# A change to a kernel

A Trainium2 kernel in raw Bass. Each change is traced through the code before it is run; then its result is given, and at the end why.

## The inputs

The reference program's inputs, by name, type and shape:

~~~text
x: float32 [16, 64, 256]
ctx_1024: float32 [16, 1601, 256]
L0_xattn_Wq: float32 [256, 256]
L0_xattn_bq: float32 [256]
L0_xattn_Wk: float32 [256, 256]
L0_xattn_bk: float32 [256]
L0_xattn_Wv: float32 [256, 256]
L0_xattn_bv: float32 [256]
L0_xattn_Wo: float32 [256, 256]
L0_xattn_bo: float32 [256]
L0_xattn_w1: float32 [64, 3]
L0_xattn_b1: float32 [64]
L0_xattn_w2: float32 [64, 64]
L0_xattn_b2: float32 [64]
L0_xattn_w3: float32 [1, 64]
L0_xattn_b3: float32 [1]
L0_attn_ln_g: float32 [256]
L0_attn_ln_b: float32 [256]
L0_attn_mix_w: float32 [256, 1, 3]
L0_attn_mix_b: float32 [256]
L0_attn_Wi: float32 [256, 256]
L0_attn_bi: float32 [256]
L0_attn_Wsin: float32 [256, 64]
L0_attn_bsin: float32 [64]
L0_attn_Wd: float32 [256, 64]
L0_attn_bd: float32 [64]
L0_attn_Wsel: float32 [256, 64]
L0_attn_bsel: float32 [64]
L0_attn_Wso: float32 [64, 256]
L0_attn_bso: float32 [256]
L0_attn_Wg: float32 [256, 256]
L0_attn_bg: float32 [256]
L0_attn_Wout: float32 [256, 256]
L0_attn_bout: float32 [256]
L0_ffn_w_gate: float32 [704, 256]
L0_ffn_w_up: float32 [704, 256]
L0_ffn_w_down: float32 [256, 704]
~~~

## The kernel

This version passes the check below. Parts that the changes do not touch are left out, as marked.

~~~python
from contextlib import ExitStack
import concourse.bass as bass
from concourse import mybir
ALU = mybir.AluOpType
ACT = mybir.ActivationFunctionType
AX = mybir.AxisListType
F32 = mybir.dt.float32
F32R = mybir.dt.float32r
I32 = mybir.dt.int32
P = 128
B = 16
SQ = 64
D = 256
DB = D // P
NTOK = B * SQ
TILES = NTOK // P
H = 16
HD = D // H
SK = 1601
NPAIR = H // 2
PPB = NPAIR // DB
QT4 = H // 4
RT = P // PPB
CH = [(0, 400), (400, 400), (800, 400), (1200, 401)]
NCH = len(CH)
CW = max(w for _, w in CH)
KTILES = (SK + P - 1) // P
KLAST = SK - (KTILES - 1) * P
KEVEN = KLAST + KLAST % 2
GW = 4 * P
S1U = NCH * NPAIR
VU = (KTILES + 1) // 2
S2U = VU * PPB
DH = 64
SD = 64
FF = 704
FT = (FF + P - 1) // P
FLAST = FF - (FT - 1) * P
FC = FF // 2
QB = 16
EPS = 1e-5
NPR = 5
VR = D + D // 2
NKF = 2
LOG_T_MAX = 2.302585092994046
LOG_T_MIN = -LOG_T_MAX
STEPS = S1U
HALF = P // 2
def before(u):
    return (u - 3, 0) if u >= 3 else ((S1U - 3, S1U - 2, S1U - 1)[(u + 1) % 3], 1)
def unit1(u):
    return u // NPAIR, S1_P[u]
PJ_PLAN = [(1, ("k", 4, 0)), (5, ("v", 4, 0)), (7, ("k", 5, 0)), (9, ("v", 5, 0)), (11, ("k", 6, 0)),
           (12, ("v", 6, 0)), (13, ("m",)), (17, ("k", 0, 1)), (19, ("v", 0, 1)), (21, ("k", 1, 1)), (23, ("v", 1, 1)),
           (25, ("k", 2, 1)), (27, ("v", 2, 1)), (29, ("k", 3, 1)), (31, ("v", 3, 1))]
N_M = sum(w[0] == "m" for _, w in PJ_PLAN)
N_OLD = sum(w[0] != "m" and w[-1] == 0 for _, w in PJ_PLAN)
N_NEW = len(PJ_PLAN) - N_M - N_OLD
CTX_AT = {1: (5, 0), 9: (6, 0), 11: (0, 1), 15: (1, 1), 20: (2, 1), 24: (3, 1), 28: (4, 1)}
UNTIL = [(lo + w - 1) // (2 * P) for lo, w in CH]
S2_IDLE = (36, 37)
S2_AT = [s for s in range(14, 14 + S2U + 2) if s not in S2_IDLE]
S1_P = [0, 1, 2, 3, 6, 7, 4, 5, 2, 3, 0, 1, 4, 5, 6, 7] + 2 * list(range(NPAIR))
STATS_AT = [1, 3, 8, 10]
MLP_AT = {5: 0, 6: 1, 7: 2}
N_MLP = len(MLP_AT)
W_AT, GELU_AT, C_AT = 2, 5, 9
FIN_AT = [14, 15]
QUERIES_AT = 22
COL = {}
for _n, _w in [("bq", 2), ("bk", 2), ("bv", 2), ("b1", 1), ("b2", 1), ("b3", 1), ("ln_g", 2), ("ln_b", 2),
               ("mix_w", 6), ("mix_b", 2), ("bi", 2), ("bsin", 1), ("bd", 1), ("bsel", 1), ("bso", 2), ("bg", 2)]:
    COL[_n] = sum(w for _, w in COL.values()), _w
NCOL = sum(w for _, w in COL.values())
NCST = 4
QN, QN_HEAD = 10, 6
WQ_CALLS = 6
WT_USES = 9
TL_USES = 15
NCONST, NLATE = 5 + 2 + 16, 8
SC_DIFF, SC_SUMS, SC_VAR, SC_CLIP, SC_N = 2, 7, 15, 16, 22
FIN_PV, FIN_RCP, FIN_N = 4, 6, 8
SETUP_KV = 6 * DB
SETUP_HALVES = SETUP_KV + 4
SETUP_MV = SETUP_LN = SETUP_HALVES + 2 * TILES
SETUP_ALL = SETUP_LN + TILES + DB + 3 + 3
WQ_SLOT = {0: {6: 0, 12: 1, 18: 2, 24: 3}, 1: {10: 4, 16: 5}}
W_SLOT = {1: {12: 0, 14: 1, 16: 2, 18: 3, 21: 4, 24: 5}, 2: {12: 6, 14: 7, 16: 8}}
T_AT = {"wo": 20, "h_t": 26, "state": 29, "u": 31, "g": 33, "y": 42, "out": 44, "x_t": 51, "gate0": 53, "up0": 55,
        "gate1": 57, "up1": 60, "h_t0": 75, "h_t1": 77, "down": 78}
LN_AT = [22, 24, 46]
X1_AT, Z_AT = 25, 43
QUANT_AT = {LN_AT[2] + 1: (0, range(0, 4), range(0, 5)), LN_AT[2] + 2: (0, range(5, 7), range(5, 10)),
            T_AT["up1"] + 2: (1, range(0, 2), range(0, 2)), T_AT["up1"] + 3: (1, range(2, 4), range(2, 5)),
            68: (1, range(5, 7), range(5, 10))}
QUANT_POOL_AT = {LN_AT[2] + 1: (0, range(4, 5)), LN_AT[2] + 2: (0, range(7, 10)), T_AT["up1"] + 3: (1, range(4, 5)),
                 68: (1, range(7, 10))}
TD_STEPS = ["x1a", "bn2", "ag2", "xin", "bn3", "ag3", "h0", "c1g0", "c1g1", "c2g0", "c2g1", "c3g0", "c3g1", "dec",
            "dec2", "drive", "selh", "zero", "scan", "ss", "gg", "y0", "y1", "x2a", "bn4", "ag4", "xn4", "gate0", "up0",
            "gate1", "up1", "outs"]
TD = {n: i for i, n in enumerate(TD_STEPS)}
TD_N = len(TD_STEPS)
TA_STEPS = ["ht0", "ht1", "xst", "dec", "sel", "u0", "u1", "g0", "g1", "xq", "th0", "th1", "hq0", "hq1"]
TA = {n: i for i, n in enumerate(TA_STEPS)}
TA_N = len(TA_STEPS)
TG_STEPS = ["xt", "var2", "rstd2", "var3", "rstd3", "x1", "base", "zm", "zt", "var4", "rstd4"]
TG = {n: i for i, n in enumerate(TG_STEPS)}
TG_N = len(TG_STEPS)
class Slot:
    def __init__(self, it, r, b=None, back=0):
        self.it, self.r, self.b, self.back = it, r, b, back
        self.first = 1 if b is None else 0
        self.par = r % 2
        self.tail = b is None or 3 <= b <= B + 2
        self.last = None
        if back == 0 and r == 1 and (b is None or 5 <= b <= B + 3):
            self.last = Slot(it, r, b, 1)
    def lin(self, k, c=0):
        return self.it * (2 * k) + (2 * k * self.first + k * self.r + c)
    def tile(self, k, c=0):
        return self.it * k + (c - k + k * self.first - k * self.back)
    def prev(self):
        if self.b is None:
            return Slot(self.it, self.r - 1)
        return Slot((self.b - 2) // 2, 1 + (self.b - 2) % 2, self.b - 1)
    def unit(self, step, lag):
        return (self, step - lag) if step >= lag else (self.prev(), STEPS + step - lag)
    def second(self, step, lag):
        at, s = (step - lag, self)
        if at < S2_AT[0]:
            at, s = STEPS + at, self.prev()
        return s, (S2_AT.index(at) if at in S2_AT else S2U)
    def td(self, name):
        return self.tile(TD_N, 1 if name is None else TD[name] + 2)
    def ta(self, name):
        return self.tile(TA_N, TA[name] + 1)
    def tg(self, name):
        return self.tile(TG_N, TG[name] + 1)
    def quant_alone(self):
        return self.b is not None and self.b >= B + 2
    def tl(self, use):
        return self.tile(TL_USES, use + 1)
    def qc(self, call):
        return self.tile(2 * QN, QN * (WQ_CALLS + call + 1))
    def q32(self, off):
        return self.it * 128 + 128 * ((self.r + off) // 2 + 1 + self.first)
    def context_at(self, step):
        return step in CTX_AT and self.has(*((-1, B - 2) if CTX_AT[step][1] else (0, B - 1)))
    def place(self, w, off):
        return (self.par + off + w) % NKF
    def has(self, lo, hi):
        return self.b is None or lo <= self.b <= hi
    def pj(self, n):
        if self.b is None:
            return self.lin(N_M + N_OLD + N_NEW, N_NEW + N_OLD + N_NEW - (N_M + N_OLD + N_NEW) + n)
        full = N_M + N_OLD + N_NEW
        if self.b == -1:
            return n
        if self.b == 0:
            return N_NEW + n
        if self.b <= B - 1:
            return N_NEW + N_OLD + N_NEW + full * (self.b - 1) + n
        return N_NEW + N_OLD + N_NEW + full * (B - 2) + N_M + N_OLD + n
    def after(self, what):
        return next(use + 1 for _, use, w in self.plan() if w == what)
    def plan(self):
        got = []
        for step, what in PJ_PLAN:
            if what[0] == "m":
                ok = self.has(1, B)
            elif what[-1] == 0:
                ok = self.has(0, B - 1)
            else:
                ok = self.has(-1, B - 2)
            if ok:
                got.append((step, self.pj(len(got)), what))
        return got
def need(eng, sem, value):
    if isinstance(value, int) and value <= 0:
        return
    eng.wait_ge(sem, value)
def run(eng, slot):
    for b in (-1, 0, 1, 2, 3, 4):
        slot(Slot((b - 1) // 2, 1 + (b - 1) % 2, b))
    with eng.bass.Fori(1, B // 2 - 2, engines=(eng.engine,), hint_back_edge=True) as it:
        slot(Slot(it, 1))
        slot(Slot(it, 2))
    for b in range(B - 1, B + 4):
        slot(Slot((b - 1) // 2, 1 + (b - 1) % 2, b))
def build(nc, t, q_dram, out):
    ctx = ExitStack()
    with ctx:
        def sb(name, shape, dt=F32):
            return ctx.enter_context(nc.sbuf_tensor(name, shape, dt))
        def ps(name):
            return ctx.enter_context(nc.psum_tensor(name, [P, 512], F32))
        def sem(name):
            return ctx.enter_context(nc.semaphore(name))
        ident = sb("ident", [P, P])
        blockmask = sb("blockmask", [P, 4])
        cst = sb("cst", [P, NCST])
        cols = sb("cols", [P, NCOL])
        bvs = sb("bvs", [P, DB, DB])
        bvp = sb("bvp", [P, DB])
        hmask = sb("hmask", [P, DB, H])
        halves = sb("halves", [P, 8])
        wo = sb("wo", [P, DB, D])
        wkv = sb("wkv", [P, 2, 2, DB, D], F32R)
        w1m = sb("w1m", [P, 3, DH])
        fm = sb("fm", [P, 3, 2, NPAIR])
        w2s = sb("w2s", [DH, P])
        w3b = sb("w3b", [DH, P])
        wi, wg2, wout = (sb(n, [P, DB, D]) for n in ("wi", "wg2", "wout"))
        wst = sb("wst", [P, 3, DB, SD])
        wso = sb("wso", [SD, D])
        late = sb("late", [P, 2 * FT * D + DB * FF])
        gate_raw, up_raw = (late[:, FT * D * i:FT * D * (i + 1)].rearrange("p (a b) -> p a b", b=D) for i in range(2))
        qt = late[:, 0:DB * NTOK].rearrange("p (a b) -> p a b", b=NTOK)
        down_raw = late[:, 2 * FT * D:2 * FT * D + DB * FF].rearrange("p (a b) -> p a b", b=FF)
        gate_t, up_t = (sb(n, [P, DB, FF]) for n in ("gate_t", "up_t"))
        down_t = sb("down_t", [P, FT, D])
        stage = sb("stage", [P, VU, DB, 2 * P])
        cr = sb("cr", [P, NKF, 2, DB, 2 * P], F32R)
        kt = [sb(f"kt{i}", [P, DB, SK + 2]) for i in range(2)]
        vt = [sb(f"vt{i}", [P, KTILES * VR]) for i in range(2)]
        xs = xn = vt[1][:, 0:TILES * D].rearrange("p (a b) -> p a b", b=D)
        xnt = kt[1][:, :, 0:NTOK]
        def vblocks(i):
            return vt[i][:, :].rearrange("p (k n) -> p k n", n=3 * HD)
        def vhead(i, k, m, g, r, j):
            at = VR * k + 3 * HD * (4 * g + 2 * (r // 2) + j) + HD * (r % 2)
            return vt[i][0:m, at:at + 2 * HD]
        qbd = [sb(f"qbd{i}", [P, DB, P]) for i in range(2)]
        q2bd = [sb(f"q2bd{i}", [P, DB, P]) for i in range(2)]
        sx = sb("sx", [P, DB, P])
        shrow = sb("shrow", [P, DB, P], F32R)
        ones_r = sb("ones_r", [P, P], F32R)
        ering = sb("ering", [P, 3, CW])
        pring = sb("pring", [P, NPR, GW])
        wk, wv = (pring[:, i, :].rearrange("p (a b) -> p a b", b=D) for i in range(2))
        wq = pring[:, 2, :].rearrange("p (a b) -> p a b", b=D)
        w1b = pring[:, 3, 0:3 * DH].rearrange("p (a b) -> p a b", b=DH)
        idle = sb("idle", [P, 1])
        ksum = sb("ksum", [P, DB, 2 * P + 1])
        negm = [sb(f"negm{i}", [P, NPAIR, NCH]) for i in range(2)]
        est = sb("est", [P, NPAIR, NCH, 6])
        feat = [sb(f"feat{i}", [P, 4, NPAIR]) for i in range(2)]
        st = sb("st", [P, 3, NPAIR, NCH])
        es = sb("es", [P, 2, NPAIR, NCH, 2])
        r8 = sb("r8", [P, 5, NPAIR])
        hm = sb("hm", [P, DB, H])
        hid = sb("hid", [DH, 2, H])
        lt = sb("lt", [P, 3, H])
        ccol = sb("ccol", [P, DB])
        fin = sb("fin", [P, 3, DB, SQ])
        attnt = sb("attnt", [P, DB, P])
        bns = sb("bns", [P, 8, 6])
        mv = sb("mv", [P, 8, 2])
        rstd = sb("rstd", [P, 8])
        powh = sb("powh", [P, 8])
        epst = sb("epst", [P, 8])
        taken = [0]
        def part(n):
            taken[0] += n
            return late[:, taken[0] - n:taken[0]]
# ... lines 266 to 311 left out
        def col(name, k=0, n=P):
            return cols[0:n, COL[name][0] + k:COL[name][0] + k + 1]
# ... lines 314 to 318 left out
            def wide(x):
                return x.unsqueeze(2).to_broadcast([P, nb, QB])
# ... lines 321 to 345 left out
        def blocks16(v):
            return v.rearrange("p (a b) -> p a b", b=QB)
        def hidden_rows(call):
            v = (xn4, hb)[call]
            return blocks16(v[:, :]), v.shape[1] // QB
        def weight_rows(call):
            if call < 4:
                v = (gate_raw, up_raw)[call // 2][:, 3 * (call % 2):3 * (call % 2) + 3, :].rearrange("p a b -> p (a b)")
            else:
                v = down_raw[:, call - 4, :]
            return blocks16(v), v.shape[1] // QB, QN * call
        block = ctx.enter_context(nc.Block())
        def bank_of(s, what):
            return tlp if s.b == -1 and what[0] == "v" else pjp
        def span(start, size):
            return slice(start, start + size) if isinstance(start, int) else bass.ds(start, size)
        @block.sync
        def _(sp):
            def rowblocks(name):
                return t[name].rearrange("(c p) n -> p c n", p=P)
            def load_context(w, batch):
                lo = 2 * P * w
                n = min(2 * P, SK - lo)
                sp.dma_start(stage[:, w, :, 0:n], t["ctx"][batch, :, lo:lo + n]
                             .rearrange("a (c p) k -> p (a c) k", p=P)).then_inc(ctx_in[w], 16)
# ... lines 371 to 398 left out
            def load_queries(par, start):
                src = q_dram[:, span(start, SQ)].rearrange("(g r d) n -> r d g n", g=DB, d=HD)
                for r in range(2 * PPB):
                    i = r % 2
                    sp.dma_start(qbd[par][HD * r:HD * r + HD, :, SQ * i:SQ * i + SQ], src[r, :, :, :]
                                 ).then_inc(q_in[par], 16)
            sp.wait_ge(q_zero, 1)
            load_queries(0, 0)
            def slot(s):
                if s.tail and s.r == 1:
# ... lines 409 to 411 left out
                    sp.dma_start(xt[:, :], t["x"][span(s.tile(P), P), :]).then_inc(xt_in, 16)
# ... lines 413 to 421 left out
                if s.last:
                    need(sp, td, s.last.td("outs"))
                    sp.dma_start(out[span(s.last.tile(P), P), :], outs[:, :]).then_inc(out_done, 16)
# ... lines 425 to 437 left out
        def _(pe):
# ... lines 439 to 508 left out
            def scores(s, u):
# ... lines 510 to 512 left out
                if u == 0:
                    need(pe, q_in[s.par], s.q32(0))
                if u == (NCH - 1) * NPAIR:
                    need(pe, ks_ready, s.lin(1, 1))
                was, back = before(u)
# ... lines 518 to 522 left out
            def unit2(v):
                k = 2 * (v // PPB)
                return k, (S1_P[S2_AT[v] % STEPS] + 2) % PPB, [min(P, SK - P * (k + i)) for i in range(min(2, KTILES - k))]
            def scores2(s, units):
                for v in units:
# ... lines 528 to 589 left out
                def blocks(w, rhs):
                    for g in range(DB):
                        for d in range(DB):
                            last = nc.tensor.matmul(tlp[:, P * g:P * g + P], w[:, d, P * g:P * g + P], rhs[:, d, :],
                                                    start=(d == 0), stop=(d == DB - 1))
                    return last
# ... lines 596 to 742 left out
            def gelu(s, n):
                need(act, mlp_full, s.lin(N_MLP, n + 1 - N_MLP))
                nc.scalar.activation(hid[:, n, :], tlp[0:DH, 0:H], ACT.Gelu,
                                     bias=col("b1" if n == 0 else "b2", 0, DH)).then_inc(mlp_free, 1)
            def split_context(s, w, off):
                need(act, ctx_in[w], s.lin(16, 16 * off + 16))
                if w < NKF:
                    need(act, pj_full, s.after(("v", VU + w - NKF, 0)) if s.has(0, B) else 0)
                elif ("v", w - NKF, off) in [what for _, _, what in s.plan()]:
                    need(act, pj_full, s.after(("v", w - NKF, off)))
                else:
                    need(act, pj_full, s.prev().after(("v", w - NKF, 1)))
                n = 2 * P if w < VU - 1 else KEVEN
                nc.scalar.activation(cr[:, s.place(w, off), 0, :, 0:n], stage[:, w, :, 0:n],
                                     ACT.Identity).then_inc(ctx_hi, 1)
            def exp1(s, u):
                c, p = unit1(u)
                w = CH[c][1]
                need(act, s1_max, s.lin(S1U, u + 1))
                was, back = before(u)
                need(act, s1_sum, s.lin(S1U, was + 1 - S1U * back))
                nc.scalar.activation(ering[:, u % 3, 0:w], s1p[u % 3][:, 0:w], ACT.Exp,
                                     bias=negm[s.par][:, p, c:c + 1]).then_inc(s1_exp, 1)
            def exp2(s, v):
                k = v // PPB
                m, n = (P, GW) if k < VU - 1 else (KLAST, GW // 2)
                need(act, s2_full, s.lin(S2U, v + 1 - S2U))
                last = v - NPR if v >= NPR else S2U - 1 - (S2U - 1 - v) % NPR - S2U
                need(act, pv_done, s.lin(S2U, last + 1 - S2U))
                nc.scalar.activation(pring[0:m, v % NPR, 0:n], s2p[v % 2][0:m, 0:n], ACT.Exp).then_inc(s2_exp, 1)
# ... lines 773 to 863 left out
        def _(pool):
# ... lines 865 to 871 left out
            def divide(s):
                need(pool, fin_c, s.lin(FIN_N, FIN_RCP - 2 * FIN_N))
                nc.gpsimd.tensor_tensor(fin[:, 1, :, :], fin[:, 1, :, :], fin[:, 2, :, :], ALU.mult).then_inc(fin_c, 1)
                need(pool, fin_c, s.lin(FIN_N, FIN_RCP + 1 - 2 * FIN_N))
                bv = bvp[:, :].unsqueeze(2).to_broadcast([P, DB, SQ])
                nc.gpsimd.tensor_tensor(attnt[:, :, SQ * s.par:SQ * s.par + SQ], fin[:, 1, :, :], bv,
                                        ALU.add).then_inc(fin_c, 1)
            def tail(s, pos):
                if pos == 0:
                    need(pool, xt_in, s.tile(16, 16))
# ... lines 882 to 899 left out
                if pos in QUANT_POOL_AT and not s.quant_alone():
                    call, ops = QUANT_POOL_AT[pos]
                    quantize(pool, nc.gpsimd, *hidden_rows(call), s.tile(2 * QN, QN * (WQ_CALLS + call)), ops)
            def key_sums(s, use, what):
                _, w, off = what
                m = 2 * P if w < VU - 1 else KLAST
                k = kt[(s.par + off) % 2]
                was = k[:, :, 0:m] if w == 1 else ksum[:, :, 0:m]
                need(pool, pj_free, use + 1)
                need(pool, ks_part, s.lin(VU - 1, (VU - 1) * off + w - 1))
                if w == 1:
                    need(pool, ks_ready, s.lin(1, off))
                nc.gpsimd.tensor_tensor(ksum[:, :, 0:m], was, k[:, :, 2 * P * w:2 * P * w + m],
                                        ALU.add).then_inc(ks_part, 1)
# ... lines 914 to 938 left out
        def _(dve):
            class Chain:
                def __init__(self, sem_, base):
                    self.sem, self.base, self.n = sem_, base, 0
                def __call__(self, ins, wait=True):
                    ins.then_inc(self.sem, 1)
                    self.n += 1
                    if wait:
                        dve.wait_ge(self.sem, self.base + self.n)
# ... lines 948 to 999 left out
            def weights(call):
                if call == 0:
                    dve.wait_ge(late_in, 16 * NLATE)
                else:
                    dve.wait_ge(qc, QN * call)
                quantize(dve, nc.vector, *weight_rows(call), range(QN_HEAD))
            def maxima(s, u):
                ch, p = unit1(u)
                w = CH[ch][1]
                need(dve, s1_full, s.lin(S1U, u + 1))
                if ch == NCH - 1:
                    nc.vector.tensor_copy(feat[s.par][:, 0:2, p], s1p[u % 3][:, w:w + 2])
                nc.vector.tensor_reduce(negm[s.par][:, p, ch:ch + 1], s1p[u % 3][:, 0:w], AX.X, ALU.max,
                                        negate=True).then_inc(s1_max, 1)
            def sums(s, u):
                ch, p = unit1(u)
                need(dve, s1_exp, s.lin(S1U, u + 1))
                nc.vector.bn_stats(est[:, p, ch, :], ering[:, u % 3, 0:CH[ch][1]]).then_inc(s1_sum, 1)
            def statistics(s, part):
# ... lines 1019 to 1021 left out
                def wide(x):
                    return x.unsqueeze(2).to_broadcast([P, NPAIR, NCH])
                if part == 0:
                    c = Chain(sc, s.lin(SC_N, -SC_N))
# ... lines 1026 to 1034 left out
                    c(nc.vector.tensor_tensor(
                        fm[:, 0:2, :, :], f[:, 0:2, :].unsqueeze(2).to_broadcast([P, 2, 2, NPAIR]),
                        cst[:, 0:2].unsqueeze(1).unsqueeze(3).to_broadcast([P, 2, 2, NPAIR]), ALU.mult))
                    assert c.n == SC_SUMS
                elif part == 1:
# ... lines 1040 to 1044 left out
                    c(nc.vector.tensor_tensor(both, both, st[:, 1:3, :, :].rearrange("p a b c -> p (a b c)").unsqueeze(2)
                                              .to_broadcast([P, 2 * NPAIR * NCH, 2]), ALU.mult))
                    c(nc.vector.tensor_reduce(r8[:, 0:2, :], es[:, :, :, :, :].rearrange("p a b c d -> p a b (c d)"),
                                              AX.X, ALU.add))
# ... lines 1049 to 1064 left out
                elif part == 3:
# ... lines 1066 to 1068 left out
                    c(nc.vector.tensor_tensor(hm[:, :, :], it_.unsqueeze(1).to_broadcast([P, DB, H]),
                                              hmask[:, :, :],
                                              ALU.mult), False)
                    c(nc.vector.tensor_scalar(r8[:, 0, :], lt[:, 2, 0:NPAIR], cst[:, 0:1], None, ALU.mult))
                    c(nc.vector.tensor_reduce(ccol[:, :], hm[:, :, :], AX.X, ALU.add), False)
                    c(nc.vector.scalar_tensor_tensor(out=r8[:, 1, :], in0=lt[:, 2, NPAIR:H], scalar=cst[:, 1:2],
                                                     in1=r8[:, 0, :], op0=ALU.mult, op1=ALU.add))
                    c(nc.vector.scalar_tensor_tensor(
# ... lines 1077 to 1083 left out
            def key_column(s, what):
                need(dve, ks_part, s.lin(VU - 1, (VU - 1) * (what[-1] + 1)))
                nc.vector.tensor_reduce(kt[(s.par + what[-1]) % 2][:, :, SK], ksum[:, :, :], AX.X,
                                        ALU.add).then_inc(ks_ready, 1)
# ... lines 1088 to 1101 left out
            def divide(s):
                c = Chain(fin_c, s.lin(FIN_N, FIN_PV - 2 * FIN_N))
                c(nc.vector.stream_shuffle(fin[:, 2, :, :], fin[:, 0, :, :], [(r + HD) % 32 for r in range(32)]))
                c(nc.vector.reciprocal(fin[:, 2, :, :], fin[:, 2, :, :]), False)
                assert FIN_PV + c.n == FIN_RCP
            def tail(s, pos, now):
                def chain(first):
                    return Chain(td, s.tile(TD_N, TD[first] + 1))
# ... lines 1110 to 1125 left out
                elif pos == LN_AT[1] + 1:
                    need(dve, tg, s.tg("rstd3"))
                    need(dve, td, s.td("ag3"))
                    need(dve, out_done, s.tile(16, 16))
# ... lines 1130 to 1201 left out
                if pos in QUANT_AT:
# ... lines 1203 to 1207 left out
                    quantize(dve, nc.vector, *hidden_rows(call), s.tile(2 * QN, QN * (WQ_CALLS + call)), ops)
# ... lines 1209 to 1238 left out
def kernel(**inputs):
# ... lines 1240 to 1244 left out
    t = {n: nc.dram_tensor(f"in_{n}", a.shape, mybir.dt.from_np(a.dtype), kind="ExternalInput").ap()
         for n, a in arrays.items()}
    q_dram = nc.dram_tensor("q_dram", (D, NTOK), F32, kind="Internal").ap()
    out = nc.dram_tensor("out_y", (NTOK, D), F32, kind="ExternalOutput").ap()
# ... lines 1249 to 1251 left out
def layout(inputs, np):
    v = {n: np.asarray(a) for n, a in inputs.items()}
    x_, a_ = "L0_xattn_", "L0_attn_"
    def c(a):
        return np.ascontiguousarray(a)
    def column(a):
        a = a.reshape(-1)
        if a.size == 1:
            return np.broadcast_to(a.reshape(1, 1), (P, 1))
        if a.size < P:
            return np.concatenate([a, np.zeros(P - a.size, a.dtype)]).reshape(P, 1)
        return a.reshape(-1, P).T
# ... lines 1264 to 1267 left out
    p = np.arange(P)
    head = np.zeros((P, QT4, 2, NPAIR), np.float32)
    for g in range(QT4):
        for j in range(2):
# ... lines 1272 to 1294 left out
~~~

## The check

Each version is built for the chip and then run in the instruction-level simulator with its race detector on. The run must end, and the outputs must be finite and agree with the reference within bounds. A version can fail by a data race, a semaphore race, a deadlock, NaN or inf, wrong values, a read of memory that it has not written, or a refusal by the build. The simulator fills memory that was never written with NaN and refuses most reads of bytes that still belong to an earlier tile.

## Change 1, to the kernel above

~~~diff
--- before.py
+++ after.py
@@ -50,7 +50,7 @@
     return (u - 3, 0) if u >= 3 else ((S1U - 3, S1U - 2, S1U - 1)[(u + 1) % 3], 1)
 def unit1(u):
     return u // NPAIR, S1_P[u]
-PJ_PLAN = [(1, ("k", 4, 0)), (5, ("v", 4, 0)), (7, ("k", 5, 0)), (9, ("v", 5, 0)), (11, ("k", 6, 0)),
+PJ_PLAN = [(1, ("k", 4, 0)), (3, ("v", 4, 0)), (5, ("k", 5, 0)), (9, ("v", 5, 0)), (11, ("k", 6, 0)),
            (12, ("v", 6, 0)), (13, ("m",)), (17, ("k", 0, 1)), (19, ("v", 0, 1)), (21, ("k", 1, 1)), (23, ("v", 1, 1)),
            (25, ("k", 2, 1)), (27, ("v", 2, 1)), (29, ("k", 3, 1)), (31, ("v", 3, 1))]
 N_M = sum(w[0] == "m" for _, w in PJ_PLAN)
@@ -58,9 +58,9 @@
 N_NEW = len(PJ_PLAN) - N_M - N_OLD
 CTX_AT = {1: (5, 0), 9: (6, 0), 11: (0, 1), 15: (1, 1), 20: (2, 1), 24: (3, 1), 28: (4, 1)}
 UNTIL = [(lo + w - 1) // (2 * P) for lo, w in CH]
-S2_IDLE = (36, 37)
+S2_IDLE = (38, 39)
 S2_AT = [s for s in range(14, 14 + S2U + 2) if s not in S2_IDLE]
-S1_P = [0, 1, 2, 3, 6, 7, 4, 5, 2, 3, 0, 1, 4, 5, 6, 7] + 2 * list(range(NPAIR))
+S1_P = [0, 1, 2, 3, 4, 5, 6, 7, 2, 3, 0, 1, 4, 5, 6, 7] + 2 * list(range(NPAIR))
 STATS_AT = [1, 3, 8, 10]
 MLP_AT = {5: 0, 6: 1, 7: 2}
 N_MLP = len(MLP_AT)
~~~

### Trace

1. The diff, hunk by hunk.
   - `PJ_PLAN`: `("v",4,0)` moves from step 5 to 3, and `("k",5,0)` from 7 to 5. Touched: `pjp`, `kt`, `vt`, `cr`, `ksum`, `pj_full`, `pj_free`, `ctx_lo`, `ks_part`.
   - `S2_IDLE`: (36,37) becomes (38,39), which changes `S2_AT`. Touched: `s2p`, `pring`, `s2_full`, `s2_exp`, `pv_done`.
   - `S1_P`: chunk 0 becomes 0..7. Touched: `negm`, `est`, `qbd` row tiles, and `unit2`.

2. Does the list order in `PJ_PLAN` change? It stays k4, v4, k5, v5, k6, v6, m, and so on. `plan()` numbers uses by `self.pj(len(got))`, so every `after(...)` value is unchanged. N_M=1, N_OLD=6 and N_NEW=8 are also unchanged. The steps 1, 3, 5, 9, 11 remain ascending. No semaphore threshold visible through `after` moves.

3. Is `S2_AT` still the right length? S2U = 7*4 = 28. `range(14, 44)` has 30 entries and two are removed, leaving 14..37 and 40..43, which is 24+4 = 28. `second` returns S2U at steps 6 and 7 (38, 39) as the no-unit marker, where it previously did so at 4 and 5.

4. Does `unit2` still cover each pair once per key block? It uses `(S1_P[S2_AT[v] % STEPS] + 2) % PPB` with PPB=4.
   - v=0..3, steps 14..17: pairs 6,7,0,1 give 0,1,2,3.
   - v=16..19, steps 30,31,32,33: pairs 6,7,0,1 give 0,1,2,3.
   - v=20..23, steps 34..37, indices 2..5: pairs 2,3,4,5 give 0,1,2,3. The old steps 34,35,38,39 read 2,3 and then old indices 6,7 = 4,5, the same result.
   - v=24..27, steps 40..43, indices 8..11: pairs 2,3,0,1 give 0,1,2,3.
   The middle groups, 18..29, read 2,3,4,5 / 6,7,0,1 / 2,3,4,5, all giving 0..3. The map from v to head is identical to before. Had only one of the two lists changed, v=22,23 would have repeated or used another order; together they match.

5. Does `S1_P` still visit each (chunk, pair) once? Chunk 0 is 0..7, chunk 1 is 2,3,0,1,4,5,6,7, and chunks 2 and 3 are 0..7. Each is a permutation. `maxima`, `exp1` and `sums` all use `unit1(u)` or the same `S1_P[u]`, so `negm[...,p,c]` and `est[:,p,ch,:]` agree in the printed lines. `sums` now writes pairs 4,5 before 6,7; `sums` and `statistics` run on the DVE, and a reader of the previous batch's `est` would already have to precede pairs 0..3, whose place is the same.

6. `kt` reuse: does k5 overwrite keys that the second pass still reads? Key block 5 belongs to v=20..23, now at global steps 34..37; k5 is at 32+5 = 37. The other blocks line up likewise: block 0 at 14..17 with k0 at 17, and block 4 at 30..33 with k4 at 33. Previously block 5 ended at 39 with k5 at 39. The evacuation wait is left out (`project`). The projection itself writes PSUM, and the ordinal v=23 is unchanged, so a counted wait keeps its meaning.

7. `vt` reuse: block 4 units run at 30..33, and v4 moves to 35. The steady pattern is block 0 at 14..17 and v0 at 19, the same +5 offset. Could PE wait on `pj_free` for v4 at k5 (37) before issuing the PV that evacuation needs? The offset v0 19 → k1 21 after units ending at 17 equals v4 35 → k5 37 after units ending at 33. The relative order is one already exercised. The `values` and `slot` lags are not printed.

8. `cr` supply: k5 at step 5 needs `split_context(5,0)`, issued by ACT at step 1 under `CTX_AT`. That split waits for `s.prev().after(("v", 3, 1))`, at previous step 31. The split of 6 at step 9 waits for v4, now step 3, hence earlier. Split (0,1) at 11 waits for v5 at 9. No `CTX_AT` event lies between 1 and 9, so a count taken at step 3 or 5 equals the one taken at 5 or 7.

9. MLP at steps 5..7 and the shifted second pass: `exp2` for v=22,23 waits for `pv_done` of v-5 = 17,18 (units at 31,32), which precede units 36,37. `gelu` waits for `mlp_full`. The extra ACT work near step 5 depends on earlier PE units only. The exact interleave is in `slot`, left out; no cycle appears in the printed lines.

10. PSUM: `s1p[u % 3]` is ordered by `before(u)`, unchanged. The second-pass unit shares its step with pair p and takes `(p+2)%4`, so the row tiles still differ: at step 4 they are 0 and 2. Banks `s1p`, `s2p`, `pjp` and `tlp` are distinct tensors, so the row tiles of the first pass and the second pass do not meet in a bank.

11. Weighing: the three edits are mutually consistent, and the block, pair and projection alignments hold. The riskiest access is the k5 evacuation into `kt` right after v=23; the alignment 34..37 against 37 matches that of blocks 0..4, while its wait line is unseen. The forecast is a pass.

Verdict before the run: it passes the check (chance of passing: 84 in 100).

### Result

The version passed the check. It also gave the right result on a Trainium2 chip.

## Why change 1 passed

A near version produced NaN or inf:

~~~text
NonfiniteError: fin has 80 nonfinite elements, 0.48828125%
~~~

From that version to this one:

~~~diff
--- before.py
+++ after.py
@@ -61,5 +61,5 @@
 S2_IDLE = (38, 39)
 S2_AT = [s for s in range(14, 14 + S2U + 2) if s not in S2_IDLE]
-S1_P = [0, 1, 2, 3, 6, 7, 4, 5, 2, 3, 0, 1, 4, 5, 6, 7] + 2 * list(range(NPAIR))
+S1_P = [0, 1, 2, 3, 4, 5, 6, 7, 2, 3, 0, 1, 4, 5, 6, 7] + 2 * list(range(NPAIR))
 STATS_AT = [1, 3, 8, 10]
 MLP_AT = {5: 0, 6: 1, 7: 2}
~~~

The change could most easily have broken the map from second-pass units to row tiles, `(S1_P[S2_AT[v] % STEPS] + 2) % PPB` in `unit2`. With `S2_IDLE = (38, 39)`, units v=20..23 fall on steps 34..37, indices 2..5 of `S1_P`. The new list gives pairs 2,3,4,5, hence tiles 0,1,2,3: each once for key block 5.

The near version kept `6, 7, 4, 5` in chunk 0. Indices 2..5 then read 2,3,6,7, so the tiles are 0,1,0,1: two are computed twice and tiles 2 and 3 never. Its run reported `fin has 80 nonfinite elements`, and the only line that differs is `S1_P`. The code thus ties the fault to this map. How a repeated and a missing tile became nonfinite, rather than merely wrong, the message does not show. The old pairing also held: idle steps (36, 37) put v=22,23 on indices 6,7, where the old list had pairs 4,5. The rule that each group of four units must cover four tiles comes from the code.

The trace in hindsight. Step 4 decided it, and it foresaw the near version's fault: v=22,23 "would have repeated". Its steps and pairs recount correctly.

Step 6 is right where it treats k5 as overwriting keys being read. Units 34..37 read the previous slot's `kt[1 - s.par]`, and `("k", 5, 0)` fills `kt[(s.par + off) % 2]` with off 0, which is the same buffer. Consecutive batches have opposite `par`. Step 11 repeats this as "k5 evacuation into `kt` right after v=23".

Steps 5, 7, 9 and 10 leaned partly on left-out `statistics`, `values`, `slot` or PSUM declarations. The pass settles their doubts in the simulator, and the separate chip run gave the right result.

To carry over. When idle steps of one schedule move and its units take their tile from another schedule's list, recompute the tile of every unit in each group and check that each tile appears exactly once. Before fearing an overwrite, work out the buffer index of both batches.
